# A change to a kernel

A Trainium2 kernel in raw Bass. Each change is traced through the code before it is run; then its result is given, and at the end why.

## The inputs

From the reference program:

~~~python
kernel_name = 'mk_sandwich_d2_jaxref_r4_96a8b0'
~~~

The reference program's inputs, by name, type and shape:

~~~text
L0_attn_x: float32 [2, 2048, 256]
L0_attn_w_attn: float32 [768, 256]
L0_attn_w_proj: float32 [256, 256]
L0_ffn_gate_w: float32 [8, 256]
L0_ffn_w1: float32 [8, 256, 704]
L0_ffn_w2: float32 [8, 704, 256]
L0_ffn_w3: float32 [8, 256, 704]
L0_ffn_sw1: float32 [256, 384]
L0_ffn_sw2: float32 [384, 256]
L0_ffn_sw3: float32 [256, 384]
L1_attn_Wq: float32 [256, 256]
L1_attn_Wk: float32 [256, 256]
L1_attn_Wv: float32 [256, 256]
L1_attn_Wo: float32 [256, 256]
L1_attn_G1: float32 [256, 16]
L1_attn_G2: float32 [16, 256]
L1_attn_gamma: float32 [256]
L1_attn_beta: float32 [256]
L1_attn_theta: float32 [16, 1, 16]
L1_ffn_wf: float32 [256, 256]
L1_ffn_uf: float32 [256, 256]
L1_ffn_bf: float32 [256]
L1_ffn_wi: float32 [256, 256]
L1_ffn_ui: float32 [256, 256]
L1_ffn_bi: float32 [256]
L1_ffn_wc: float32 [256, 256]
L1_ffn_uc: float32 [256, 256]
L1_ffn_bc: float32 [256]
L1_ffn_wo: float32 [256, 256]
L1_ffn_uo: float32 [256, 256]
L1_ffn_bo: float32 [256]
L1_ffn_in_c: float32 [256]
~~~

## The kernel

This version passes the check below. Parts that the changes do not touch are left out, as marked.

~~~python
from contextlib import ExitStack, contextmanager
import numpy as np
import concourse.bass as bass
from concourse import mybir
P = 128
F32 = mybir.dt.float32
F16 = mybir.dt.float16
I32 = mybir.dt.int32
ALU = mybir.AluOpType
ACT = mybir.ActivationFunctionType
AX_X = mybir.AxisListType.X
LANES = (0, 1)
# ... lines 13 to 15 left out
BLOCK = 32
# ... lines 17 to 32 left out
def semaphores(nc, phase, names):
    return {n: nc.alloc_semaphore(f"{phase}_{n}") for n in names.split()}
# ... lines 35 to 77 left out
class Loads:
    def __init__(self, nc, name, pairs):
        self.pairs, self.sem = pairs, nc.alloc_semaphore(name)
    def start(self, e):
        for dst, src in self.pairs:
            e.dma_start(dst, src).then_inc(self.sem, 16)
    def wait(self, e):
        e.wait_ge(self.sem, 16 * len(self.pairs))
def build(nc, A, dram):
    T, C = A["x"].shape
    KC = C // P
    NT = T // P
    E, F = A["w13"].shape[0] // (2 * C), A["w13"].shape[1]
    D = C // HEADS
    KF = -(-F // P)
    SPLIT = P // BLOCK
    BLOCKS = (2 * T + E * (BLOCK - 1)) // BLOCK
    MIXED = -(-E * (SPLIT - 1) // SPLIT)
    PAIRS = -(-(BLOCKS - E * (2 * SPLIT - 1)) // (2 * SPLIT))
    ONES = max(E, -(-(BLOCKS - 2 * SPLIT * PAIRS - MIXED * SPLIT) // SPLIT))
    WHOLE = 2 * PAIRS + ONES
# ... lines 99 to 103 left out
    with ExitStack() as keep:
# ... lines 105 to 108 left out
        K, at = {}, 0
        for n, v in lay.items():
            K[n] = consts[:, at:at + v.shape[1]]
            at += v.shape[1]
        logits, weight = sb("logits", [P, NT, E]), sb("weight", [P, 2, NT])
        place, source = sb("place", [P, 2, NT], I32), sb("source", [P, P // BLOCK, SLOTS], I32)
        expert = sb("expert", [P, PAIRS + ONES + MIXED * SPLIT], I32)
        stage = sb("stage", [P, SPLIT, 3 * C])
# ... lines 117 to 127 left out
        with ExitStack() as moe:
            w13 = moe.enter_context(nc.sbuf_tensor("w13", [P, E, KC, 2 * F], F32))
            assert E * KC == pieces and E * KF % pieces == 0
# ... lines 131 to 143 left out
            def then_experts(w2, xa, lead, hb, yb, mb, V):
                return experts(nc, xn1, yg, w13, lane_w, w2, xa, lead, source, expert, W, stage, tables, K, T, C, KC,
# ... lines 146 to 149 left out
            local_and_route(nc, A, moe, Sw, x1, xn1, xn1T, ysh, logits, weight, place, source, expert, K, T, C, KC, NT, E,
                            PAIRS, ONES, MIXED, first, others, shared, later, w13_piece, w2_piece, then_experts, then_attention)
def local_and_route(nc, A, keep, Sw, x1, xn1, xn1T, ysh, logits, weight, place, source, expert, K, T, C, KC, NT, E, PAIRS,
                    ONES, MIXED, first, others, shared, later, w13_piece, w2_piece, then_experts, then_attention):
    assert T <= 4096
    SPLIT = P // BLOCK
    WHOLE, JOBS = 2 * PAIRS + ONES, PAIRS + ONES
# ... lines 157 to 163 left out
    R = 2 * P
# ... lines 165 to 171 left out
    S = semaphores(nc, "wa", f"xa0 xa1 {outs} xno0 xno1 xts0 xts1 w13 set vb_set mv1 rs1 ap1 xnTp xnT k q v k1 km kmg"
                             " qT vb S mx sub exp pTp pTa pTb pv rec yn yTp yT z st2 mv2 ve2 rs2 ln2 xo mv3 rs3 ap3"
                             " x1p x1T ltp lt lgp lg")
    V = semaphores(nc, "sr", "xt0 xt1 xt2 ha hb hc ga gb gT y yo yst0 yst1 w2"
                             " v e0 e1 x0 x1 pt eq hot token rows mm slot spread src")
    lead = [nc.alloc_semaphore(f"lead{L}") for L in LANES]
    with memory(nc, "wa") as (sb, ps):
        wqkv, wp = sb("wqkv", [P, KC, 3 * C]), sb("wp", [P, KC, C])
        keys = Loads(nc, "l_wk", [(wqkv[:, :, C:2 * C], kcn(A["w_attnT"])[:, :, C:2 * C])])
        own = Loads(nc, "l_wa", [(wqkv[:, :, 0:C], kcn(A["w_attnT"])[:, :, 0:C]),
                                 (wqkv[:, :, 2 * C:3 * C], kcn(A["w_attnT"])[:, :, 2 * C:3 * C]), (wp[:], kcn(A["w_projT"]))])
        XA = [sb(f"xa{r}", [P, C]) for r in range(RX)]
        XO = [sb(f"xo{r}", [P, C]) for r in range(RO)]
        B = [{} for L in LANES]
        X1T = [sb(f"x1T{r}", [P, KC, P]) for r in range(4)]
        LT = sb("lt", [P, P])
        for names in ((("xn1", [P, C]), ("km", [P, KC, HC, P]), ("pr", [P, HEADS, WIN]), ("pT", [P, NB, P])),
                      (("xn", [P, C]), ("xnT", [P, KC, P]), ("qT", [P, KC, P]), ("k1", [P, P]), ("mx", [P, HEADS]),
                       ("rec", [P, HEADS]), ("yn", [P, C]), ("yT", [P, KC, P]), ("zn", [P, C]),
                       ("vb", [P, 2, NB, 2, D + 1]))):
            for L, d in enumerate(B):
                d |= {n: sb(f"{n}{L}", z) for n, z in names}
        for L, d in enumerate(B):
            d["ln1"], d["ln2"], d["ln3"] = Norm(sb, f"lna{L}"), LayerNorm(sb, f"lnb{L}"), Norm(sb, f"lnc{L}")
        bS, bP, bY = ps("S", [P, KC, 512]), ps("P", [P, 2, 512]), ps("Y", [P, 512])
        bxk, bqv, bZ = ps("xk", [P, 512]), ps("qv", [P, 512]), ps("Z", [P, 512])
    w2 = keep.enter_context(nc.sbuf_tensor("w2", [P, E * (A["w2"].shape[0] // E // P), C], F32))
    xa = [keep.enter_context(nc.sbuf_tensor(f"slot_xa{L}", [P, C], F32)) for L in LANES]
    bA, bB, bC, bR, pfx, ptot, psrc = bqv, bxk, bS[:, 0], bS[:, 1], bP[:, 0], bP[:, 1], bY
    pspread = bY[:, P:P + SPLIT * SLOTS].rearrange("p (a n) -> p a n", a=SPLIT)
    with memory(nc, "sr") as (sb, ps):
        sw1, sw3, sw2 = (Sw[n] for n in ("sw1", "sw3", "sw2"))
        XT = [Sw[f"xt{r}"] for r in range(3)]
        GT, YO = ([Sw[f"{n}{L}"] for L in LANES] for n in ("g", "yo"))
        m1, m2, top = sb("m1", [P, NT]), sb("m2", [P, NT]), sb("top", [P, NT])
        eq, ex = sb("eq", [P, NT, E]), sb("ex", [P, NT, E])
        pick = [sb("pick0", [P, NT, E]), sb("pick1", [P, NT, E])]
        rest, rs, dm = sb("rest", [P, NT, E]), sb("rs", [P, NT]), sb("dm", [P, NT])
        mask, inc, pos = sb("mask", [P, E, NT]), sb("inc", [P, E * NT]), sb("pos", [P, E, NT])
        tot = sb("tot", [P, E * NT])
        bi, blk, cum, first_row = sb("bi", [P, E], I32), sb("blk", [P, E]), sb("cum", [P, E]), sb("first", [P, E])
        pair_ends, one_ends = sb("pair_ends", [P, E + 1]), sb("one_ends", [P, E + 1])
        own_rows, rest_blk, rest_cum = sb("own_rows", [P, E]), sb("rest_blk", [P, E]), sb("rest_cum", [P, E])
        jump, end_rows, jump2 = sb("jump", [P, E]), sb("end_rows", [P, E]), sb("jump2", [P, E])
        past, past2 = (b[:].rearrange("p t e -> p (t e)").rearrange("p (e t) -> p e t", e=E) for b in (eq, rest))
        cmp, se = sb("cmp", [P, max(PAIRS, MIXED * SPLIT), E]), sb("se", [P, max(PAIRS, MIXED * SPLIT)])
        pi, row, slot = sb("pi", [P, NT], I32), sb("row", [P, 2, NT]), sb("slot", [P, 2, NT])
        hot = [{"r": sb(f"r_is{L}", [P, Q, P], F16), "s": sb(f"slot_is{L}", [P, Q, SLOTS], F16)} for L in range(3)]
        token, slot_token = sb("token", [P, Q]), sb("slot_token", [P, SLOTS])
        flat = mask[:].rearrange("p e t -> p (e t)")
    ex_tensor, ex_vector, ex_scalar, ex_gpsimd, ex_sync, X = then_experts(
        w2, xa, lead, [bP[:, 0], bP[:, 1], bqv, bxk], [bY, bZ], [bS[:, 0], bS[:, 1]], V)
    keep.close()
    S |= {"first": first.sem, "keys": keys.sem, "own": own.sem, "others": others.sem, "shared": shared.sem}
    cleared = [*S.values(), *V.values()]
    for sem in cleared:
        nc.release_semaphore(sem)
    la_tensor, la_vector, la_scalar, la_gpsimd, la_sync, Z = then_attention(X)
    S3 = bS[:].rearrange("p r (h k) -> p (r h) k", k=WIN)
# ... lines 231 to 236 stand in the diff
    def hot_groups(q):
        n = (q - FIRST_HOT) * 6 - 1
        return tuple(range(max(a, 0), min(a + 3, G)) for a in (n - 3, n)) if 0 <= n + 3 and n - 3 < G else ((), ())
    def row0(g):
        return g // HALF * (T // 2) + g % HALF * R
    def pair_at(b):
        return b // 2 % 2 * 4 + b // 4 * 2 + b % 2
    def by_half(xn):
        return xn[:].rearrange("p (c k) -> p k c", k=KC)
    def load_tokens(e, g):
        if g >= 3:
            e.wait_ge(V["hc"], g - 2)
        for L in LANES:
            e.wait_ge(S[f"xts{L}"], 16 * (row0(g) // R + 1))
        e.dma_start(XT[g % 3][:], kcn(xn1T)[:, :, row0(g):row0(g) + R]).then_inc(V[f"xt{g % 3}"], 16)
    def store_shared(e, g):
        e.wait_ge(V["yo"], g + 1)
        e.dma_start(ysh[row0(g):row0(g) + R, :].rearrange("(q p) c -> p q c", p=P),
                    YO[g % 2][:]).then_inc(V[f"yst{g % 2}"], 16)
    def sync(e):
        for s in range(STEPS):
            for i in tile(s, 0, NT):
                if i >= 2:
                    e.wait_ge(S["ap1"], i - 1)
                if i >= RX:
                    e.wait_ge(S["xo"], i - RX + 1)
                e.dma_start(XA[i % RX][:], rows(A["x"], i)).then_inc(S[f"xa{i % 2}"], 16)
                if i >= 2 and i % 2 == 0 or i == NT - 1:
                    for dst, src in w13_piece((i - 1) // 2):
                        e.dma_start(dst, src).then_inc(S["w13"], 16)
                if i == 3:
                    shared.start(e)
                if i == 5:
                    later.start(e)
            for i in tile(s, 7, NT):
                e.wait_ge(S["ap3"], i + 1)
                e.dma_start(rows(xn1, i), B[i % 2]["xn1"][:]).then_inc(S[f"xno{i % 2}"], 16)
            for i in tile(s, 8, NT):
                e.wait_ge(S["x1T"], i + 1)
                e.dma_start(kcn(xn1T)[:, :, i * P:(i + 1) * P], X1T[i % 4][:]).then_inc(S[f"xts{i % 2}"], 16)
            for i in tile(s, 5, NT):
                e.wait_ge(S["xo"], i + 1)
                e.dma_start(rows(x1, i), XO[i % RO][:]).then_inc(S[f"out{i % RO}"], 16)
            if s == NT:
                for g in range(3):
                    load_tokens(e, g)
            if s == NT + 4:
                load_tokens(e, 3)
        load_tokens(e, 4)
        e.wait_ge(S["w13"], 48 * (NT // 2))
        for r in range(RO):
            e.wait_ge(S[f"out{r}"], 16 * (NT // RO))
        for L in LANES:
            e.wait_ge(S[f"xno{L}"], 16 * (NT // 2))
            e.wait_ge(S[f"xts{L}"], 16 * (NT // 2))
        e.wait_ge(S["lg"], NT // 4)
        for q in range(EARLY, NG + 2):
            for p in range((q - EARLY) * 2, min((q - EARLY + 1) * 2, PIECES)):
# ... lines 295 to 302 left out
        ex_sync(e, 0, JOBS - 2)
        la_sync(e, True)
        ex_sync(e, JOBS - 2, JOBS)
# ... lines 306 to 348 left out
    def spread(e):
        e.wait_ge(V["slot"], 1)
        for a in range(SPLIT):
            for b in range(SPLIT):
# ... lines 353 to 355 left out
    def tensor(e):
        first.wait(e)
        for s in range(STEPS):
# ... lines 359 to 373 left out
            for i in tile(s, 4, NT):
# ... lines 375 to 380 left out
                for b in range(NB):
                    at = pair_at(b)
                    for w in range(2):
                        o = e.matmul(Y[64 * w:64 * w + 64, at * 34:(at + 1) * 34],
                                     d["pT"][:, b, 64 * w:64 * w + 64],
                                     d["vb"][:, w, at].rearrange("p h d -> p (h d)"), start=True, stop=True)
# ... lines 387 to 427 left out
            for i in tile(s, 2, NT):
# ... lines 429 to 439 left out
                else:
                    own.wait(e)
# ... lines 442 to 499 left out
    def vector(e):
# ... lines 501 to 535 left out
        def count():
# ... lines 537 to 543 left out
            cut(blk[:], 2 * SPLIT, PAIRS, pair_ends)
            then(e.tensor_scalar(jump[:], own_rows[:], float(2 * P), None, ALU.mult))
            then(e.tensor_copy(blk[:], rest_blk[:]))
            cut(blk[:], SPLIT, ONES, one_ends)
# ... lines 548 to 578 left out
        def owners():
            for ends_e, at, n in ((pair_ends[:, 1:E + 1], 0, PAIRS), (one_ends[:, 1:E + 1], PAIRS, ONES),
                                  (rest_cum[:], JOBS, MIXED * SPLIT)):
                then(e.tensor_tensor(cmp[:, 0:n], bc(ends_e, 1, n), bc(K["slot"][:, 0:n], 2, E), ALU.is_le))
                then(e.tensor_reduce(se[:, 0:n], cmp[:, 0:n], AX_X, ALU.add))
                then(e.tensor_scalar(expert[:, at:at + n], se[:, 0:n], float(E - 1), None, ALU.min))
# ... lines 585 to 667 left out
        for q in range(EARLY, NG + 1):
# ... lines 669 to 686 left out
            if q == FIRST_HOT + 3:
                e.wait_ge(V["spread"], 1)
                e.tensor_scalar(source[:], pspread, float(SPLIT), K["quarter"], ALU.mult, ALU.add).then_inc(V["src"], 1)
# ... lines 690 to 694 left out
    def scalar(e):
# ... lines 696 to 709 left out
        own.start(e)
# ... lines 711 to 769 left out
            if s == NT + 4:
                shared_rows(0)
            if s == THIRD:
                silu(EARLY)
        for q in range(EARLY, NG + 1):
            for g in tile(q, 0, NG):
                if g > EARLY:
                    silu(g)
            if q == NG:
                e.wait_ge(V["src"], 1)
                e.wait_ge(S["w13"], 48 * (NT // 2))
                e.wait_ge(V["y"], NG - 1)
                ex_scalar(e, "first")
            shared_rows(q - 1)
            if q == FIRST_HOT + 2:
                e.wait_ge(V["x0"], 1)
                e.activation(ex[:], ex[:], ACT.Exp).then_inc(V["e0"], 1)
                e.wait_ge(V["x1"], 1)
                e.activation(dm[:], dm[:], ACT.Exp).then_inc(V["e1"], 1)
        e.wait_ge(V["yo"], NG)
        for L in LANES:
            e.wait_ge(V[f"yst{L}"], 16 * (NG // 2))
        ex_scalar(e, "main")
        la_scalar(e, True)
        ex_scalar(e, "last")
        la_scalar(e, False)
    def gpsimd(e):
        e.memset(B[1]["vb"][:], 0.0).then_inc(S["set"], 1)
        first.wait(e)
        for s in range(STEPS):
            for i in tile(s, 5, NT):
                ln_rstd(e, S, 2, i, B[i % 2]["ln2"], K["half"])
            for i in tile(s, 2, NT):
                d = B[i % 2]
                e.wait_ge(S["k1"], i + 1)
                if i >= 2:
                    e.wait_ge(S["S"], i - 1)
                e.tensor_tensor(d["km"][:, 1], bc(d["k1"][:], 1, HC), bc(K["head_of_16"], 2, P),
                                ALU.mult).then_inc(S["kmg"], 1)
            for i in tile(s, 5, NT):
                e.wait_ge(S["ln2"], i + 1)
                if i >= RO:
                    e.wait_ge(S[f"out{i % RO}"], 16 * (i // RO))
                    e.wait_ge(S["ap3"], i - RO + 1)
                e.tensor_tensor(XO[i % RO][:], B[i % 2]["zn"][:], XA[i % RX][:], ALU.add).then_inc(S["xo"], 1)
            for i in tile(s, 1, NT):
                norm_scale(e, S, "1", i, B[i % 2]["ln1"], K["half"], 3)
            for i in tile(s, 6, NT):
                norm_scale(e, S, "3", i, B[i % 2]["ln3"], K["half"], 3)
        for m in range(G):
            d = hot[m % 3]
            e.wait_ge(V["eq"], m + 1)
            if m >= 2:
                e.wait_ge(V["token"], m // 2)
            e.tensor_tensor(d["s"][:], d["s"][:], bc(token[:], 2, SLOTS), ALU.mult).then_inc(V["hot"], 1)
            if m % 2:
                e.wait_ge(V["hot"], m + 1)
                e.tensor_scalar(token[:], token[:], float(Q * P), None, ALU.add).then_inc(V["token"], 1)
# ... lines 828 to 843 stand in the diff
        block.scalar(scalar)
        block.vector(vector)
        block.gpsimd(gpsimd)
        block.tensor(tensor)
    finish(nc, {f"ex_{n}": v for n, v in X.items()} | {f"la_{n}": v for n, v in Z.items()})
def shared_space(W, space, A, C, KC):
    KF, EW, R, lane = A["sw1"].shape[1] // P, A["gateT"].shape[1], 2 * P, space.shape[1] // 2
    for at, names in ((0, (("gateT", KC, EW), ("xt1", KC, R), ("xt2", KC, R), ("g0", KF, R))),
                      (lane, (("xt0", KC, R), ("g1", KF, R), ("yo0", 2, C), ("yo1", 2, C)))):
        for name, k, n in names:
            W[name] = space[:, at:at + k * n].rearrange("p (k n) -> p k n", k=k)
            at += k * n
        assert at <= 2 * lane
TWO_PI = 2 * np.pi
TURN_HI = 6.28125
TURN_MID = float(np.float32(round((TWO_PI - TURN_HI) * 2 ** 21) / 2 ** 21))
TURN_LO = float(TWO_PI - TURN_HI - TURN_MID)
TO_INT = 1.5 * 2 ** 23
PI_BELOW = float(np.nextafter(np.float32(np.pi), np.float32(0)))
def stage_views(stage, A, names):
    flat, at, views = stage[:].rearrange("p j n -> p (j n)"), 0, {}
    for name, a in names:
        k, n = A[a].shape[0] // P, A[a].shape[1]
        views[name] = chunks(flat[:, at:at + k * n], k)
        at += k * n
    assert at <= flat.shape[1]
    return views
def mixed_space(W, C, KC, KF, F):
    a, b = (W[n][:].rearrange("p k n -> p (k n)") for n in ("wqk", "wvg"))
    return {"g": a[:, 0:F], "yo": a[:, 0:C], "xT": chunks(a[:, F:F + KC * P], KC),
            "gT": chunks(b[:, 0:KF * P], KF), "xa": b[:, KF * P:KF * P + C]}
def experts(nc, xn1, yg, w13, lane_w, w2, xa, lead, source, expert, W, stage, tables, K, T, C, KC, E, PAIRS, ONES, MIXED, F,
            later, wide, hb, yb, mb, V):
    KF = -(-F // P)
    FULL = F // P
    JOBS = PAIRS + ONES
    SLOTS = 2 * PAIRS + ONES
    assert F % P == 64 and KF == UNITS
    S = semaphores(nc, "ex", "xT h si g y yo yst wa wb"
                             " pos ang trnq trn hi mid lo ahead red cs cst"
                             " mpad mxa mxT mst mread mh0 mh1 msi0 msi1 mg0 mg1 mgTp mgTa mgTb my myo myst")
    S |= {f"xa{L}": lead[L] for L in LANES}
    NG = 2 * ((T // 2 - LATE // 2 * P) // (2 * P))
    RING, R = 7, 2 * P
    with memory(nc, "ex") as (sb, _):
        flat = lane_w[:].rearrange("p l k f -> p (l k f)")
        lanes = flat[:, 0:RING * KC * R].rearrange("p (r k n) -> p r k n", r=RING, k=KC)
        at = RING * KC * R
        gT = [sb("gT", [P, KF, R])[:], flat[:, at:at + KF * R].rearrange("p (k n) -> p k n", k=KF)]
        at += KF * R
        xT = [sb("xT", [P, KC, R])[:], flat[:, at:at + KC * R].rearrange("p (k n) -> p k n", k=KC)]
        assert at + KC * R <= flat.shape[1]
        yo = sb("yo", [P, 2, C])
        SPLIT = P // BLOCK
        M = mixed_space(W, C, KC, KF, F)
        TURNS = T // 2 // P
        pos, ang = sb("pos", [P, TURNS]), sb("ang", [P, C])
        trn, red, cs = (sb(n, [P, 2, C]) for n in ("trn", "red", "cs"))
        LEAD = ONES // 2
        ORDER = (*range(PAIRS, PAIRS + LEAD), *range(PAIRS), *range(PAIRS + LEAD, JOBS))
        def is_pair(n):
            return ORDER[n] < PAIRS
        def width(n):
            return R if is_pair(n) else P
        def slots_of(n):
            return (2 * ORDER[n], 2 * ORDER[n] + 1) if is_pair(n) else (PAIRS + ORDER[n],)
        def ticks_of(n):
            first = sum(len(slots_of(j)) for j in range(n))
            return tuple(range(first, first + len(slots_of(n))))
        def turn(h, first):
            return ((h - first) // 3,) if h >= first and (h - first) % 3 == 0 and (h - first) // 3 < TURNS else ()
        HALF0, TAIL, KH = 3 * R, F - FULL * P, KF // 2
        FILLS = (1, 2, 3, 4, 6, 7)
        def mixed(h, part):
            m = (h - 8 - part) // 8
            return (m,) if h >= 8 + part and (h - part) % 8 == 0 and m < MIXED else ()
        def fill_of(h):
            return [(m, n) for n, part in enumerate(FILLS) for m in mixed(h, part)]
        quarters = xn1.rearrange("t (b n) -> (t b) n", n=KC * BLOCK)
        def gather(e, rows_in, slot, done):
            for a in range(SPLIT):
                e.indirect_dma_start(rows_in[:, a * KC * BLOCK:(a + 1) * KC * BLOCK], None, quarters,
                                     bass.IndirectOffsetOnAxis(ap=source[:, a, slot:slot + 1], axis=0)).then_inc(done, 16)
        def lane(n):
            return (0, 1) if is_pair(n) else (n % 2,)
        def uses(q, n):
            return sum(q in lane(j) for j in range(n))
        def last_use(q, n):
            return max([j for j in range(n) if q in lane(j)], default=-1)
        def gpsimd(e, n0, n1):
            for n in range(n0, n1):
                for q, i in zip(lane(n), slots_of(n)):
                    if last_use(q, n) >= 0:
                        e.wait_ge(S["xT"], last_use(q, n) + 1)
                    gather(e, xa[q], i, S[f"xa{q}"])
                for h in ticks_of(n):
                    for m in mixed(h, 0):
                        if m >= 1:
                            e.wait_ge(S["mxT"], m)
                        gather(e, M["xa"], SLOTS + m, S["mxa"])
        def sync(e, n0, n1):
            for n in range(n0, n1):
                i, q = slots_of(n)[0], width(n) // P
                e.wait_ge(S["yo"], n + 1)
                e.dma_start(yg[i * P:(i + q) * P, :].rearrange("(q p) c -> p q c", p=P), yo[:, 0:q]).then_inc(S["yst"], 16)
                for h in ticks_of(n):
                    for m in mixed(h, 5):
                        e.wait_ge(S["myo"], m + 1)
                        e.dma_start(rows(yg, SLOTS + m), M["yo"]).then_inc(S["myst"], 16)
                    if h == SLOTS - 6:
                        e.wait_ge(S["myst"], 16 * MIXED)
                        wide.start(e)
                    for u in turn(h, 5):
                        e.wait_ge(S["cs"], u + 1)
# ... lines 958 to 963 stand in the diff
                return
            if m == AHEAD:
                e.wait_ge(V["yo"], NG)
                for L in LANES:
# ... lines 968 to 974 stand in the diff
        def block(j):
            return slice(BLOCK * j, BLOCK * j + BLOCK)
        def fill(e, h, blocks):
            for m, n in fill_of(h):
                if n % 2:
                    e.wait_ge(S["mread"], 3 * m + n // 2 + 1)
                elif m or n:
                    e.wait_ge(S[("my", "mh0", "mh1")[n // 2]], m + (n > 0))
                for j in blocks:
                    at = JOBS + SPLIT * m + j
                    x = e.value_load(expert[0:1, at:at + 1], min_val=0, max_val=E - 1)
                    if n < 4:
                        c0, c1 = ((0, HALF0), (HALF0, 2 * F))[n // 2]
                        o = e.tensor_copy(stage[:, j:j + 1, 0:c1 - c0], w13[:, bass.ds(x, 1), n % 2, c0:c1])
                    else:
                        o = e.tensor_copy(stage[:, j, 0:KH * C].rearrange("p (k n) -> p k n", k=KH),
                                          w2[:, bass.ds(KF * x + (n - 4) * KH, KH), :])
                if j == SPLIT - 1:
                    o.then_inc(S["mst"], 1)
        def mixed_up(e, k, c0, c1, out):
            for j in range(SPLIT):
                o = e.matmul(out[block(j), 0:c1 - c0], M["xT"][:, k, block(j)], stage[:, j, c0:c1],
                             start=(k == 0), stop=(k == KC - 1))
            return o
        def mixed_products(e, h):
            for m, n in fill_of(h):
                e.wait_ge(S["mst"], len(FILLS) * m + n + 1)
                if n == 0:
                    e.wait_ge(S["mxT"], m + 1)
                    if m >= 1:
                        e.wait_ge(S["myo"], m)
                if n == 2:
                    e.wait_ge(S["mg0"], m + 1)
                if n < 4:
                    mixed_up(e, n % 2, 0, 2 * R, mb[0])
                    o = mixed_up(e, n % 2, 2 * R, HALF0 if n < 2 else 2 * F - HALF0, mb[1])
                else:
                    if n == 4:
                        e.wait_ge(S["mgTa"], m + 1)
                        e.wait_ge(S["mgTb"], m + 1)
                    for k in range(KH):
                        c = (n - 4) * KH + k
                        for j in range(SPLIT):
                            o = e.matmul(mb[0][block(j), 0:C], M["gT"][:, c, block(j)], stage[:, j, k * C:(k + 1) * C],
                                         start=(c == 0), stop=(c == KF - 1))
                o.then_inc(S[("mread", "mh0", "mread", "mh1", "mread", "my")[n]], 1)
            for m in mixed(h, 5):
                e.wait_ge(S["mg1"], m + 1)
                for c in range(FULL):
                    e.transpose(mb[c // 4][:, c % 4 * P:(c % 4 + 1) * P], M["g"][:, c * P:(c + 1) * P], K["ident"])
                e.transpose(mb[1][0:64, P:2 * P], M["g"][:, FULL * P:F], K["ident"]).then_inc(S["mgTp"], 1)
        def mixed_copies(e, h):
            four = mb[0].rearrange("p (c x n) -> p c x n", x=2, n=P)
            for m in mixed(h, 2):
                e.wait_ge(S["mh0"], m + 1)
                if m >= 1:
                    e.wait_ge(S["myst"], 16 * m)
                e.activation(chunks(M["g"][:, 0:2 * P], 2), four[:, :, 0], ACT.Silu)
                e.activation(M["g"][:, 2 * P:3 * P], mb[1][:, 0:P], ACT.Silu).then_inc(S["msi0"], 1)
            for m in mixed(h, 4):
# ... lines 1035 to 1037 left out
            for m in mixed(h, 5):
                e.wait_ge(S["mgTp"], m + 1)
                e.copy(M["gT"][:, 0:4], chunks(mb[0], 4)).then_inc(S["mgTa"], 1)
            for m in mixed(h, 7):
                e.wait_ge(S["my"], m + 1)
                e.copy(M["yo"], mb[0][:, 0:C]).then_inc(S["myo"], 1)
        def mixed_gates(e, h):
            four = mb[0].rearrange("p (c x n) -> p c x n", x=2, n=P)
            for m in mixed(h, 2):
# ... lines 1047 to 1050 left out
            for m in mixed(h, 4):
# ... lines 1052 to 1055 left out
            for m in mixed(h, 5):
# ... lines 1057 to 1065 left out
        def rows_turned(e, n):
            for q in lane(n):
                e.wait_ge(S[f"xa{q}"], 16 * SPLIT * uses(q, n + 1))
# ... lines 1069 to 1073 left out
        def mixed_turned(e, h):
            for m in mixed(h, 0):
                e.wait_ge(S["mxa"], 16 * SPLIT * (m + 1))
# ... lines 1077 to 1092 left out
        def product(e, n):
            y = e.value_load(expert[0:1, ORDER[n]:ORDER[n] + 1], min_val=0, max_val=E - 1)
# ... lines 1095 to 1102 left out
        def tensor(e, part):
            if part == "last":
                product(e, JOBS - 1)
            for n in range(JOBS if part == "main" else 0):
                for u in range(UNITS):
# ... lines 1108 to 1112 left out
                    if u == UNITS - 1 and is_pair(n):
# ... lines 1114 to 1137 left out
        def scalar(e, part):
# ... lines 1139 to 1143 left out
            if part == "last":
                result_copied(e, JOBS - 1)
                return
            e.wait_ge(S["pos"], 1)
            for n in range(JOBS):
                w = width(n)
                for u in range(UNITS):
                    m = UNITS * n + u
                    src = hb[m % len(hb)]
                    e.wait_ge(S["h"], m + 1)
                    if u == 0 and n >= 2:
                        e.wait_ge(S["y"], n - 1)
                    if u < FULL:
                        e.activation(gT[n % 2][:, u, 0:w], src[:, 0:w], ACT.Silu).then_inc(S["si"], 1)
                    else:
                        e.activation(gT[n % 2][64:P, u, 0:w], src[0:64, 0:w], ACT.Silu).then_inc(S["si"], 1)
                    fetch(e, m + AHEAD, 0, "wa")
                    if u == 1:
                        for h in ticks_of(n):
                            tables_on_scalar(e, h)
                    if u == 1 and n >= 1:
                        result_copied(e, n - 1)
                    if u == 2:
                        mixed_copies(e, ticks_of(n)[0])
                    if u == UNITS - 1 and is_pair(n):
                        mixed_copies(e, ticks_of(n)[1])
        def less(e, part, src, done):
            e.scalar_tensor_tensor(red[:], trn[:], -part, src, ALU.mult, ALU.add).then_inc(S[done], 1)
        def tables_on_vector(e, h):
            for u in turn(h, 4):
                e.wait_ge(S["trnq"], u + 1)
                e.tensor_scalar(trn[:], trn[:], TO_INT, TO_INT, ALU.add, ALU.subtract).then_inc(S["trn"], 1)
                e.wait_ge(S["trn"], u + 1)
                if u >= 1:
                    e.wait_ge(S["cs"], u)
                less(e, TURN_HI, bc(ang[:], 1, 2), "hi")
            for u in turn(h, 5):
                e.wait_ge(S["hi"], u + 1)
                less(e, TURN_MID, red[:], "mid")
                e.wait_ge(S["mid"], u + 1)
                less(e, TURN_LO, red[:], "lo")
            for u in turn(h, 6):
                e.wait_ge(S["lo"], u + 1)
                e.tensor_scalar(red[:, 0], red[:, 0], float(np.pi / 2), None, ALU.add).then_inc(S["ahead"], 1)
                e.wait_ge(S["ahead"], u + 1)
                e.tensor_scalar(red[:], red[:], PI_BELOW, -PI_BELOW, ALU.min, ALU.max).then_inc(S["red"], 1)
        def vector(e):
            e.tensor_scalar(pos[:], K["token"][:, 0:TURNS], float(T // 2), None, ALU.add).then_inc(S["pos"], 1)
            for m in range(AHEAD):
                fetch(e, m, 1, "wb")
                if m == 1:
                    rows_turned(e, 0)
            for n in range(JOBS):
                w, g = width(n), gT[n % 2]
                for u in range(UNITS):
                    m = UNITS * n + u
                    src = hb[m % len(hb)]
                    e.wait_ge(S["si"], m + 1)
                    if u < FULL:
                        e.tensor_tensor(g[:, u, 0:w], g[:, u, 0:w], src[:, w:2 * w], ALU.mult).then_inc(S["g"], 1)
                    else:
                        e.tensor_tensor(g[0:64, u, 0:w], g[64:P, u, 0:w], src[64:P, 0:w], ALU.mult).then_inc(S["g"], 1)
                    fetch(e, m + AHEAD, 1, "wb")
                    h = ticks_of(n)
                    if u == 1:
# ... lines 1209 to 1220 stand in the diff
        return tensor, vector, scalar, gpsimd, sync, S
def attention_weights(sb, A, C, KC):
    W = {n: sb(f"la_{n}", s) for n, s in (
        ("wqk", [P, KC, 2 * C]), ("wvg", [P, KC, 2 * C]), ("g2", [P, C]),
        ("gamma", [P, C]), ("beta", [P, C]), ("theta", [P, C]))}
    return W, ([(W["g2"][:], A["G2"])]
               + [(W[n][:], A[n].partition_broadcast(P)) for n in ("gamma", "beta", "theta")]), [
        (W["wqk"][:], kcn(A["Wqk"])), (W["wvg"][:, :, 0:C], kcn(A["Wv"]))]
def recurrence_weights(sb, A, C, KC):
    names = ("wf", "wi", "wc", "wo", "uf", "ui", "uc", "uo")
    W = {n: sb(n, [P, KC, C]) for n in names}
    W |= {"bias": sb("bias", [P, 3, KC]), "c_start": sb("c_start", [P, KC]), "bo": sb("bo_row", [P, C])}
    return W, ([(W[n][:], kcn(A[n])) for n in names]
               + [(W["bias"][:, g, :], A[n]) for g, n in enumerate(("bf", "bi", "bc"))]
               + [(W["c_start"][:], A["in_c"]), (W["bo"][:], A["bo"].partition_broadcast(P))])
class Norm:
    def __init__(self, sb, name):
        self.st, self.mv = sb(f"{name}_st", [P, 6]), sb(f"{name}_mv", [P, 2])
        self.ve, self.rs, self.nm = (sb(f"{name}_{n}", [P, 1]) for n in ("ve", "rs", "nm"))
def norm_stats(e, S, tag, i, ln, src, columns):
    if i >= 2:
        e.wait_ge(S[f"rs{tag}"], columns * (i - 1))
    e.bn_stats(ln.st[:], src).then_inc(S[f"mv{tag}"], 1)
    e.wait_ge(S[f"mv{tag}"], 2 * i + 1)
    e.bn_aggr(ln.mv[:], ln.st[:]).then_inc(S[f"mv{tag}"], 1)
def norm_scale(e, S, tag, i, ln, half, columns):
    n = columns * i
    e.wait_ge(S[f"mv{tag}"], 2 * i + 2)
    e.tensor_scalar(ln.ve[:], ln.mv[:, 1:2], LN_EPS, None, ALU.add).then_inc(S[f"rs{tag}"], 1)
    e.wait_ge(S[f"rs{tag}"], n + 1)
    if i >= 2:
        e.wait_ge(S[f"ap{tag}"], i - 1)
    e.tensor_tensor(ln.rs[:], ln.ve[:], half, ALU.pow).then_inc(S[f"rs{tag}"], 1)
    if columns == 3:
        e.wait_ge(S[f"rs{tag}"], n + 2)
        e.tensor_scalar(ln.nm[:], ln.mv[:, 0:1], ln.rs[:, 0:1], -1.0, ALU.mult, ALU.mult).then_inc(S[f"rs{tag}"], 1)
def norm_apply(e, S, tag, i, ln, src, dst):
    e.wait_ge(S[f"rs{tag}"], 3 * i + 3)
    e.activation(dst, src, ACT.Identity, scale=ln.rs[:, 0:1], bias=ln.nm[:, 0:1]).then_inc(S[f"ap{tag}"], 1)
def attention_recurrence(nc, A, W, Sw, xn1T, x1, ysh, yg, weight, place, tables, K, T, C, KC, ROOM, JOBS, UNITS, MIXED, later, wide, X):
    CH = 4
    HD = C // HEADS
    HALF = T // 2
    NT = T // P
    PAIRS = NT // 2
    G = ("f", "i", "c")
    ident = K["ident"]
    out = A["out"]
    dma = " ".join(f"{n}{L}" for n in ("xa", "ys", "cs", "out") for L in LANES)
    dma += " " + " ".join(f"a{k}{r}" for k in range(2) for r in range(4))
    ln = " ".join(f"{n}{t}" for n in ("mv", "rs", "ap") for t in ("0", "x", "1", "2", "3", "h"))
    S = semaphores(nc, "la", f"{dma} {ln} zero hg hTp hT gp uc0 b0 bias y0 y1 x2 xnTp xnT qkp qks vgp v th gt qr kr"
                             " tq tk qT kT en em0 em1 em2 em3 O oT U st z y ga xo wTp wT gfi nfi fi gc nc ig fc cc uo"
                             " ucb o hb h ho hc hl fx0 fx1 fx2 fx3 fst0 fst1 fh1 fh3 fs fg fy fo")
    with memory(nc, "la") as (sb, ps):
        early = []
        def first(name, shape):
            early.append(int(np.prod(shape[1:])))
# ... lines 1279 to 1293 left out
        assert sum(early) <= ROOM
# ... lines 1295 to 1315 left out
        def at(i):
            return i // 2 * P + i % 2 * HALF
        def rows2(dr, i):
            return dr[at(i):at(i) + P, :]
# ... lines 1320 to 1326 left out
        def matrices_read(e):
            e.wait_ge(X["wa"], UNITS * JOBS)
            e.wait_ge(X["wb"], UNITS * JOBS)
            e.wait_ge(X["mst"], 6 * MIXED)
        def experts_end(e):
            e.wait_ge(X["y"], JOBS)
            e.wait_ge(X["cst"], 16 * (HALF // P))
            e.wait_ge(X["yst"], 16 * JOBS)
            e.wait_ge(X["myst"], 16 * MIXED)
        def late_rows(e, j):
            if j >= 4:
                e.wait_ge(S["fh3"], j - 3)
            r0 = at(NT - LATE + j)
# ... lines 1340 to 1486 left out
        def late_units(e, j):
# ... lines 1488 to 1490 left out
            for w_up, bank, done in zip((sw1, sw3), late_banks(j), ("fh1", "fh3")):
# ... lines 1492 to 1495 left out
                o.then_inc(S[done], 1)
        def tensor(e, ahead):
# ... lines 1498 to 1503 left out
            e.wait_ge(X["yo"], JOBS)
# ... lines 1505 to 1955 left out
                    if i >= 5:
                        e.wait_ge(S["wTp"], i - 4)
                    if i >= 2:
                        e.wait_ge(S["vgp"], i - 1)
                    e.copy(B[i % 2]["xnT"][:], chunks(bX[:, 0:C], KC)).then_inc(S["xnT"], 1)
                for i in tile(s, 8, NT):
                    e.wait_ge(S["wTp"], i + 1)
                    e.wait_ge(S["xnTp"], min(i + 6, NT))
                    if i >= 4:
                        e.wait_ge(S["gc"], i - 3)
                        e.wait_ge(S["o"], i // 2 - 1)
                    e.copy(WT[i % 4][:], chunks(bX[:, C:2 * C], KC)).then_inc(S["wT"], 1)
                if not KEYS_FIRST[0] <= s < KEYS_FIRST[1]:
                    turned(e, s)
                for t in tile(s, 9, NT):
                    if t % 2:
                        gate_functions(e, t)
        def gather(e, i):
            t = i // 2 + i % 2 * PAIRS
            if i >= 4:
                e.wait_ge(S["y1"], i - 3)
            for k in range(2):
                e.indirect_dma_start(YG[k][i % 4][:], None, yg, bass.IndirectOffsetOnAxis(
                    ap=place[:, k, t:t + 1], axis=0)).then_inc(S[f"a{k}{i % 4}"], 16)
        def last_sum(e, i):
            e.wait_ge(S["ap2"], i + 1)
            if i >= 8:
                e.wait_ge(S["ap3"], i - 7)
                e.wait_ge(S["ho"], i // 2 - 3)
            e.tensor_tensor(XO[i % 8][:], B[i % 2]["zn"][:], X2[i % 8][:], ALU.add).then_inc(S["xo"], 1)
        def result(e, u):
            p = H[u % 2]
            e.wait_ge(S["aph"], u + 1)
            for q in range(2):
                o = e.tensor_tensor(p["h"][:, q], p["h"][:, q], XO[(2 * u + q) % 8][:], ALU.add)
            o.then_inc(S["ho"], 1)
        def gpsimd(e):
            half = K["half"]
            matrices_read(e)
            for n in ("state", "v", "hg"):
                e.memset(B[1][n][:], 0.0).then_inc(S["zero"], 1)
            experts_end(e)
            for i in range(2):
                gather(e, i)
            for s in range(STEPS):
                for i in tile(s, 7, NT):
                    if s >= DRAIN:
                        last_sum(e, i)
                for i in tile(s, 6, NT):
                    norm_scale(e, S, "1", i, B[i % 2]["ln1"], half, 2)
                for i in tile(s, 2, NT):
                    d = B[i % 2]
                    e.wait_ge(S["ap0"], i + 1)
                    e.wait_ge(S[f"xa{i % 2}"], 16 * (i // 2 + 1))
                    if i >= 8:
                        e.wait_ge(S["xo"], i - 7)
                        e.wait_ge(S["apx"], i - 7)
                    e.tensor_tensor(X2[i % 8][:], d["zm"][:], d["xa"][:], ALU.add).then_inc(S["x2"], 1)
# ... lines 2014 to 2019 stand in the diff
                    if s >= 4:
                        gather(e, i)
                for u in pair(s, 13):
                    if s < DRAIN:
                        result(e, u)
                for i in tile(s, 1, NT):
                    norm_scale(e, S, "0", i, B[i % 2]["ln0"], half, 3)
                for i in tile(s, 7, NT):
                    if s >= DRAIN:
                        norm_scale(e, S, "3", i, B[i % 2]["ln3"], half, 3)
                for i in tile(s, 6, NT):
                    norm_scale(e, S, "2", i, B[i % 2]["ln2"], half, 3)
                for i in tile(s, 2, NT):
                    norm_scale(e, S, "x", i, B[i % 2]["lnx"], half, 3)
                for i in tile(s, 7, NT):
                    if s < DRAIN:
                        norm_scale(e, S, "3", i, B[i % 2]["ln3"], half, 3)
                for i in tile(s, -2, NT):
                    if s < 4:
                        gather(e, i)
                for u in pair(s, 12):
                    p = H[u % 2]
                    e.wait_ge(S["mvh"], 2 * u + 2)
                    e.tensor_scalar(p["hve"][:], p["hmv"][:, :, 1], LN_EPS, None, ALU.add).then_inc(S["rsh"], 1)
                    e.wait_ge(S["rsh"], 2 * min(u, ON_ACT) + 2 * u + 1)
                    if u >= 2:
                        e.wait_ge(S["aph"], u - 1)
                    e.tensor_tensor(p["hrs"][:], p["hve"][:], half.broadcast_to([P, 2]), ALU.pow).then_inc(S["rsh"], 1)
                    if u < ON_ACT:
                        e.wait_ge(S["rsh"], 4 * u + 2)
                        for q in range(2):
                            e.tensor_scalar(p["hnm"][:, q:q + 1], p["hmv"][:, q, 0:1], p["hrs"][:, q:q + 1], -1.0, ALU.mult,
                                            ALU.mult).then_inc(S["rsh"], 1)
                for u in pair(s, 13):
                    if s >= DRAIN and u < PAIRS - 1:
                        result(e, u)
        S |= {"later": later.sem, "wide": wide.sem, "gates": gates.sem}
        return tensor, vector, scalar, gpsimd, sync, S
def inputs(given):
    def g(name):
        return np.asarray(given[name])
    def t(name):
        return np.ascontiguousarray(g(name).T)
    def padded(a, shape):
        out = np.zeros(shape, a.dtype)
        out[:a.shape[0], :a.shape[1]] = a
        return out
    ffn, att, rec = "L0_ffn_", "L1_attn_", "L1_ffn_"
    d = {"x": np.ascontiguousarray(g("L0_attn_x").reshape(-1, 256)), "w_attnT": t("L0_attn_w_attn"),
         "w_projT": t("L0_attn_w_proj"), "gateT": padded(t(ffn + "gate_w"), (256, 96)),
         "G1": padded(g(att + "G1"), (256, P)), "G2": padded(g(att + "G2"), (P, 256))}
    d |= {n: g(ffn + n) for n in ("sw1", "sw2", "sw3")}
    d["w13"] = np.stack([g(ffn + "w1"), g(ffn + "w3")], 1).reshape(-1, g(ffn + "w1").shape[-1])
    d["w2"] = np.concatenate([padded(a, (-(-a.shape[0] // P) * P, 256)) for a in g(ffn + "w2")])
    d |= {n: g(att + n) for n in ("Wv", "Wo", "gamma", "beta")}
    d |= {"Wqk": np.concatenate([g(att + "Wq"), g(att + "Wk")], 1), "theta": g(att + "theta").reshape(-1)}
    d |= {n: t(rec + n) for n in ("wf", "wi", "wc", "wo", "uf", "ui", "uc", "uo")}
    d |= {n: np.ascontiguousarray(g(rec + n).reshape(-1, P).T) for n in ("bf", "bi", "bc", "in_c")}
# ... lines 2078 to 2080 left out
def kernel(**given):
# ... lines 2082 to 2085 left out
    for name, a in inputs(given).items():
        arrays[f"in_{name}"] = a
        A[name] = nc.dram_tensor(f"in_{name}", a.shape, mybir.dt.from_np(a.dtype), kind="ExternalInput").ap()
    shape = given["L0_attn_x"].shape
    A["out"] = nc.dram_tensor("out", [shape[0] * shape[1], shape[2]], F32, kind="ExternalOutput").ap()
# ... lines 2091 to 2095 left out
~~~

## The check

Each version is built for the chip and then run in the instruction-level simulator with its race detector on. The run must end, and the outputs must be finite and agree with the reference within bounds. A version can fail by a data race, a semaphore race, a deadlock, NaN or inf, wrong values, a read of memory that it has not written, or a refusal by the build. The simulator fills memory that was never written with NaN and refuses most reads of bytes that still belong to an earlier tile. The race detector takes semaphore waits and drains, with what follows from them, as order. Queue order serves between TensorE's matmuls and transposes, except in the row-tile case below; on another engine it does not order a compute instruction's write after an earlier compute instruction's read, whatever the distance. It also counts as data races, when nothing orders them, two engines on one PSUM bank and 32-partition quadrant, reads included; two matmuls from different row tiles of one tiling mode into one bank and quadrant; and two Pool instructions in which different Q7 cores both read or both write the same 16 partitions, the cores being counted from each operand's start partition. A wait on an engine's compute instruction covers its earlier compute instructions. Most reads of SBUF or PSUM bytes last written under another tensor's name are refused, padding included.

## Change 1, to the kernel above

~~~diff
--- before.py
+++ after.py
@@ -231,6 +231,7 @@
     Y = bY[:, 0:HEADS * (D + 1)]
     Y3 = Y.rearrange("p (h d) -> p h d", h=HEADS)
     STEPS = NT + 9
+    FIRST_CLEAR, CLEARED = 8, 5
     EARLY = 2
     THIRD = NT + 6
     FIRST_HOT = 5
@@ -828,16 +829,19 @@
         e.wait_ge(V["src"], 1)
         for L in LANES:
             e.wait_ge(S[f"xno{L}"], 16 * (NT // 2))
-        ex_gpsimd(e, 0, 4)
+        ex_gpsimd(e, 0, FIRST_CLEAR)
         e.wait_ge(V["token"], G // 2)
         for n in ("h", "si", "g"):
             e.wait_ge(X[n], 1)
         for n in ("wa", "wb"):
             e.wait_ge(X[n], UNITS)
         e.wait_ge(X["yst"], 16)
-        for sem in cleared:
-            e.sem_clear(sem)
-        ex_gpsimd(e, 4, JOBS)
+        for n in range(FIRST_CLEAR, JOBS):
+            ex_gpsimd(e, n, n + 1)
+            at = (n - FIRST_CLEAR) * CLEARED
+            for sem in cleared[at:at + CLEARED]:
+                e.sem_clear(sem)
+        assert (JOBS - FIRST_CLEAR) * CLEARED >= len(cleared)
         la_gpsimd(e)
     with nc.Block() as block:
         block.sync(sync)
@@ -958,6 +962,7 @@
                         e.dma_start(rows(tables, u), cs[:].rearrange("p x c -> p (x c)")).then_inc(S["cst"], 16)
             if n1 == JOBS:
                 e.wait_ge(S["cst"], 16 * TURNS)
+        own = {}
         def fetch(e, m, k, done):
             n, u = divmod(m, UNITS)
             if n >= JOBS:
@@ -968,7 +973,9 @@
                     e.wait_ge(V[f"yst{L}"], 16 * (NG // 2))
             if m >= RING:
                 e.wait_ge(S["h"], m - RING + 1)
-            x = e.value_load(expert[0:1, ORDER[n]:ORDER[n] + 1], min_val=0, max_val=E - 1)
+            if u == 0:
+                own[done] = e.value_load(expert[0:1, ORDER[n]:ORDER[n] + 1], min_val=0, max_val=E - 1)
+            x = own[done]
             c0, c1 = u * R, min((u + 1) * R, 2 * F)
             dst, src = lanes[:, m % RING, k:k + 1, 0:c1 - c0], w13[:, bass.ds(x, 1), k, c0:c1]
             (e.tensor_copy(dst, src) if k else e.copy(dst, src)).then_inc(S[done], 1)
@@ -1209,12 +1216,15 @@
                         if n + 1 < JOBS:
                             rows_turned(e, n + 1)
                         fill(e, h[0], (2, 3))
+                        if mixed(h[0], 0):
+                            fill(e, h[0] + 1, range(SPLIT))
                         for t in h:
                             mixed_turned(e, t)
                             tables_on_vector(e, t)
                     if u == 2:
                         mixed_gates(e, h[0])
-                        fill(e, h[0] + 1, range(SPLIT) if is_pair(n) else (0, 1))
+                        if not mixed(h[0], 0):
+                            fill(e, h[0] + 1, range(SPLIT) if is_pair(n) else (0, 1))
                     if u == UNITS - 1 and is_pair(n):
                         mixed_gates(e, h[1])
                         fill(e, h[1] + 1, (0, 1))
@@ -2014,6 +2024,8 @@
                 for i in tile(s, 7, NT):
                     if s < DRAIN:
                         last_sum(e, i)
+                if s == NT + 2:
+                    e.drain()
                 for i in tile(s, -2, NT):
                     if s >= 6:
                         e.wait_ge(S["U"], i - 6)
~~~

### Trace

Step 1. The diff, in order.
- `FIRST_CLEAR, CLEARED = 8, 5`: two Python constants.
- Pool program: gathers for jobs 0..7 precede the guard waits, not jobs 0..3. From job 8 on, each job's gathers are followed by five `sem_clear`s, with an assert on the count.
- `own = {}` in `experts`; `fetch` does its `value_load` only at `u == 0`, keyed by "wa" (scalar) or "wb" (vector).
- Vector, u == 1: when `mixed(h[0], 0)` is non-empty, `fill(e, h[0] + 1, range(SPLIT))` runs here, and the u == 2 call is skipped. Touches `stage`, `mst`, `my`.
- Later Pool program: `e.drain()` at `s == NT + 2`.

Step 2. Sizes. `KC` is 2. `mixed_products` transposes FULL chunks plus one of 64 rows at `mb[1][0:64, P:2 * P]`, so FULL is 5, F is 704 and UNITS is 6. The w13 pieces number NT // 2 (three DMAs each, wait `48 * (NT // 2)`), and `E * KC == pieces`. With T at its cap of 4096, NT = 32, pieces = 16 and E = 8. BLOCKS = (8192 + 248) // 32 = 263, MIXED = 6, PAIRS = ceil(207/8) = 26, ONES = 8, JOBS = 34 and SLOTS = 60. A half-size case (E = 4) would give JOBS = 17 and room for only 45 clears, so the assert deserves a count.

Step 3. Count of `cleared`. The "wa" list has 50 names without `outs`; five load semaphores make 55, plus RO. V has 14 + 14 = 28. The total is 83 + RO. With RO 4 it is 87, which takes 18 jobs (8..25); with RO 8 it is 91, 19 jobs (8..26). Capacity is 26 * 5 = 130, so the assert holds at T = 4096. The size was inferred from the cap, so a little doubt stays on it.

Step 4. Can a clear meet a late use by the first phase? All guards still stand before the first clear: `V["src"]`, xno, `V["token"]`, `h`, `si`, `g`, `wa`/`wb` at UNITS, `yst` at 16. Clearing happens only later than before, so every increment and wait that those guards covered is still behind them. The experts' own semaphores are not in `cleared`.

Step 5. Can a clear meet an early use by the last phase, which reuses the released semaphores? The last clear sits after job 26's gathers at the latest. Job 27's gathers are issued after it by the same engine. `rows_turned` waits for xa{q} at 64 * uses, the full increments of those gathers, and the chain goes through `xT`, `h` and `y`. The tensor, vector and scalar engines reach `la_*` after their expert loops over all jobs. Sync reaches `la_sync(e, True)` after `S["yo"]` at 32, meaning job 31, which needs job 31's gathers. Had clears run through job 33, sync could have passed them; five per job ends early enough. `wide` and `later` are handed to `experts` before the release, so their semaphores are not recycled ones.

Step 6. Gathers 4..7 no longer sit behind the guards. Job 4 is a pair: `last_use(0, 4)` = 2 and `last_use(1, 4)` = 3, so it waits xT >= 3 and >= 4, the readers of those rows. Job 6 has ticks 8 and 9 and issues the mixed gather m = 0 into `M["xa"]`, inside wvg. Might that memory be in earlier use? The job waits xT >= 6 first. Row turning for job 5 is at vector job 4, u == 1, after `si` >= 26, which the scalar engine reaches only after `V["yo"]` and both yst waits. The shared phase is over by then. None of these gathers depends on a clear, and the guards after them need only early counts, so no cycle appears.

Step 7. `own[done]`. Calls come in order m = 0, 1, 2, ...: the first AHEAD, then m + AHEAD. Each job's u == 0 loads `ORDER[n]` before its u = 1..5. For m = 5, the value comes from m = 0, also when scalar's "first" and "main" parts split between them, since both run in one `scalar(e)` and one closure. Keys differ by engine, so no register crosses engines. Does vector's `fill`, which loads other values in between, overwrite it? `value_load` returns a value that is held in the dict. How its register is kept is not printed, and `e` uses values the same way in `product`; a small residual risk. The name `own` in `local_and_route` is another function's local. The last job loads at m = 198 and ends at m = 203; beyond that `n >= JOBS` returns.

Step 8. The moved fill. `mixed(h[0], 0)` is true at ticks 8, 16, ..., 48, first ticks of pairs (jobs 6, 10, ..., 26). `fill_of(h[0] + 1)` contains only n = 0 of m: at tick 9, part 1 gives m = 0; other parts miss by modulus. All four blocks were filled at u == 2 before, so the set and the `mst` order (6m + 1) are unchanged. `mixed_gates` at such a tick has no part 2, 4 or 5, so nothing was overtaken there. `fill(e, h[0], (2, 3))` at tick 8m + 8 is empty too.

Step 9. Could the earlier write hit `stage` while tensor still reads it? For m >= 1, it waits `S["my"]` >= m, the last read of the previous group. Could that wait hang? Scalar's `mixed_copies` at tick 8m + 7, job n - 1, u == 5, already waits `my` >= m, and vector at (n, 1) has waited `si` >= 6n + 2, incremented after that. The wait is already satisfied. For m = 0 there is no wait, yet job 6 lies far beyond the shared phase. At tick 56, `mixed` yields m = 6, outside MIXED, so the old path runs with nothing to fill.

Step 10. Tensor's n = 0 product needs `mst` >= 6m + 1 and `mxT` >= m + 1. Vector supplies both at u == 1, fill first and turning second. Pool's gather m waits `mxT` >= m, from the previous group, so the fill does not stand in its way.

Step 11. `e.drain()` on Pool waits only for earlier Pool work, whose own waits come before it in the queue anyway. It writes nothing and can only add order.

Step 12. Weighing. The riskiest point is the spread of clears over recycled semaphores. It closes by the count, at most 19 jobs from job 8, and by sync's `S["yo"]` wait at 32. The moved fill closes on `S["my"]` and scalar's part-7 wait. What remains is the inferred size behind the assert and the lifetime of the held register. The forecast is a pass.

Verdict before the run: it passes the check (chance of passing: 85 in 100).

### Result

The version failed with a data race.

~~~text
RaceCondition: Single-core race (core 0)
WRITE(ex_cs) without proper synchronization with prior op WRITE(sr_token) which is Pool instruction #350, but this WRITE is only synchronized with Pool instructions through #349.
Prior Instruction I-16882 :  PL TensorScalarPtr wait:S[sr_hot]>=16 out=[dt.float32@sr_token_set:[[4, 128], [1, 4]]] in=[dt.float32@sr_token_set:[[4, 128], [1, 4]], 512] op0=AluOpType.add reverse0=False op1=AluOpType.bypass reverse1=False apply_transpose=False is_tensor_scalar_addr=False is_scalar_tensor_tensor=False is_tensor_tensor_scan=False negate_second_output=False  update:S[sr_token]++1
Current Instruction I-2454 : ACT Activation wait:S[ex_red]>=1 out=[dt.float32@ex_cs_set:[[512, 128], [1, 512]]] in=[dt.float32@ex_red_set:[[512, 128], [1, 512]], 0, 1, 0] func=ActivationFunctionType.Sin  update:S[ex_cs]++1
~~~

## Trying a fix

The message says that the `Sin` write of `ex_cs` on Activation lands on bytes of `sr_token`, last written by Pool #350, while Activation is ordered only through #349. #350 is the final `token` add, at m = 15: it waits `sr_hot` >= 16 and increments `token`. Only the wait for `V["token"]` at `G // 2` = 8 covers it. Formerly that wait followed jobs 0..3, so job 4's gathers, and through `xa`, `xT` and `h` the later scalar work, carried its order. `ex_gpsimd(e, 0, FIRST_CLEAR)` now issues jobs 0..7 ahead of it. The first `cs` write, likely near tick 6 or 7, falls in jobs 5 or 6 and inherits no such order. Queue position does not complete #350. A repair can place the wait before those gathers; the other guards behind them protect only the clears.

~~~diff
--- before.py
+++ after.py
@@ -830,6 +830,6 @@
         for L in LANES:
             e.wait_ge(S[f"xno{L}"], 16 * (NT // 2))
+        e.wait_ge(V["token"], G // 2)
         ex_gpsimd(e, 0, FIRST_CLEAR)
-        e.wait_ge(V["token"], G // 2)
         for n in ("h", "si", "g"):
             e.wait_ge(X[n], 1)
~~~

Every expert gather now starts after the last `token` write, so the rows, products and `si` chain order it before the first `cs` write. The wait counts only earlier Pool increments, hence no cycle, and it still precedes every `sem_clear`. No space or count changes. The remaining risk is a second fault hidden by this one, in the spread clears, the moved `fill` or the held register; the trace gives reasons against each. Chance of passing: 88 in 100.

The patched version passed the check.

The run confirms that the moved wait removes the race and that no second fault shows in this check; the patched version was not run on a chip. It cures the fault and keeps the change. It gives up issuing jobs 0..3's gathers before the wait; placing it between jobs 3 and 4, as before, was another choice. The cause says "likely near tick 6 or 7, falls in jobs 5 or 6", a guess at left-out lines; both ticks belong to job 5.

## Why change 1 failed

Memory of a closed phase may be reused only by work that is ordered after its last access, here by a wait on that access. Before the change that wait preceded job 4's gathers, and the first `Sin` write of `cs`, which waits for the `red` made in job 5, came later. The Trainium skill's "GPSIMD Engine Reference" says consecutive Pool instructions are no barrier between Q7 cores; and to the race detector, which takes only waits and drains and what follows from them as order, a gather's completion does not prove the add landed. A late add would overwrite table values; whether it could lag five jobs on a chip is not settled.

The trace in hindsight. Step 4 is true of the clears: "All guards still stand before the first clear". It weighed the waits only as protection for the clears. The `e.wait_ge(V["token"], G // 2)` among them also protected the memory of `token` against the "ex" tensors.

Step 6 is where the trace failed. It asked what gathers 4..7 lost, but looked only at `xa`, `M["xa"]` and the shared phase, and closed with "None of these gathers depends on a clear". It did not ask which Pool writes complete through the wait they had left behind. The printed Pool loop does not wait for the final `.then_inc(V["token"], 1)`, and `turn(h, 6)` puts table work in job 5, before job 8.

Step 2 inferred T = 4096. The message supports it: four columns of 128 rows per add and 8 adds make 4096. The counts in step 3 (83 + RO) hold. The clears, held register, moved fill and drain drew no complaint in the patched version.

To carry over. When work is moved ahead of a wait, list the last reads and writes that only that wait proves complete, and check whether anything released by the moved work reuses their bytes from a closed memory phase. A later gather on the same queue does not show that an earlier Pool compute write has landed.
